# A change to a kernel

A Trainium2 kernel in raw Bass. Each change is traced through the code before it is run; then its result is given, and at the end why.

## The inputs

From the reference program:

~~~python
kernel_name = 'mk_vit_tower_d1_tok_img768_r4_bcff3e'
~~~

The reference program's inputs, by name, type and shape:

~~~text
x: float32 [128, 3, 224, 224]
L0_tok_ln1_g: float32 [768]
L0_tok_ln1_b: float32 [768]
L0_tok_W: float32 [768, 192]
L0_tok_b: float32 [192]
L0_tok_ln2_g: float32 [192]
L0_tok_ln2_b: float32 [192]
L0_attn_w_attn: float32 [192, 576]
L0_attn_b_attn: float32 [576]
L0_attn_w_proj: float32 [192, 192]
L0_attn_b_proj: float32 [192]
L0_attn_rel_emb: float32 [511, 16]
L0_ffn_g1: float32 [192]
L0_ffn_b1: float32 [192]
L0_ffn_g2: float32 [192]
L0_ffn_b2: float32 [192]
L0_ffn_Wr: float32 [192]
L0_ffn_br: float32 []
L0_ffn_Wq: float32 [192, 192]
L0_ffn_bq: float32 [192]
L0_ffn_Wk: float32 [192, 192]
L0_ffn_bk: float32 [192]
L0_ffn_Wv: float32 [192, 192]
L0_ffn_bv: float32 [192]
L0_ffn_Wo: float32 [192, 192]
L0_ffn_bo: float32 [192]
L0_ffn_Wm: float32 [192, 192]
L0_ffn_bm: float32 [192]
L0_ffn_W1: float32 [192, 768]
L0_ffn_bf1: float32 [768]
L0_ffn_W2: float32 [768, 192]
L0_ffn_bf2: float32 [192]
~~~

## The kernel

This version passes the check below. Parts that the changes do not touch are left out, as marked.

~~~python
from contextlib import ExitStack
import concourse.bass as bass
from concourse import mybir
F32 = mybir.dt.float32
F32R = mybir.dt.float32r
BF16 = mybir.dt.bfloat16
ALU = mybir.AluOpType
ACT = mybir.ActivationFunctionType
AX = mybir.AxisListType
B, C, IMG = 128, 3, 224
PS = 16
GR = IMG // PS
T = GR * GR
HT = T // 2
PD = PS * PS * C
D = 192
NH, DH = 12, 16
F = 768
# ... lines 19 to 21 left out
QH = PS // 2
KX = 2 * C * PS
NEG = -1e30
KC = ((0, 128), (128, 192))
# ... lines 26 to 36 stand in the diff
    tok_mm=1, zT_mm=1, score_mm=1, kk_mm=1, vv_mm=1, aT_mm=1, q_mm=1, k_mm=1, v_mm=1,
# ... lines 38 to 50 stand in the diff
    if second:
        return s, [(0, 1, 0), (1, 1, T)]
    return s, [(0, 0, 0), (1, 0, HT), (2, 0, 2 * HT), (2, 1, 3 * HT)]
def build(nc, ins, out):
    W = dict(ins)
    with ExitStack() as ctx:
        ctx.enter_context(nc.allow_non_contiguous_dma(reason="small weights, once"))
        def sb(name, shape, dt=F32):
# ... lines 59 to 65 stand in the diff
        tri = sb("tri", [HT, HT], BF16)
        before = sb("before", [HT, 2, T])
        notbefore = sb("notbefore", [HT, 2, T])
        slot_of = sb("slot_of", [128, 8])
        diag_of = sb("diag_of", [128, 4, DH])
        stack32 = sb("stack32", [128, SELP])
        lo_rows = sb("lo_rows", [128, 1])
        hi_half = sb("hi_half", [128, 1])
        iota32 = sb("iota32", [HT, SELP])
        ones = sb("ones", [128, 128])
        epsc = sb("epsc", [HT, 2])
        nhalf = sb("nhalf", [HT, 2])
        tokw = sb("tokw", [128, QH, D + 1])
        tok_g = sb("tok_g", [KX, QH])
        tok_bb = sb("tok_bb", [KX, QH])
        tok_bias = sb("tok_bias", [HT, D])
        ln2g = sb("ln2g", [HT, D])
        ln2b = sb("ln2b", [HT, D])
# ... lines 84 to 95 stand in the diff
        b1 = sb("b1", [128, 2])
        g2 = sb("g2", [128, 2])
# ... lines 98 to 108 left out
        fbm = sb("fbm", [HT, D])
        bf1 = sb("bf1", [128, F // 128])
# ... lines 111 to 117 stand in the diff
        var1 = sb("var1", [HT, 2])
        ve1 = sb("ve1", [HT, 2])
        rstd1 = sb("rstd1", [HT, 2])
        y_row = sb("y_row", [HT, 2, D])
        bn_y = sb("bn_y", [HT, 2, 6])
# ... lines 123 to 129 stand in the diff
        mv_a = sb("mv_a", [HT, 2, 2])
        ve3 = sb("ve3", [HT, 2])
# ... lines 132 to 140 stand in the diff
        v_sb = sb("v_sb", [128, 2, NH, 32])
        negmax = sb("negmax", [HT, 4, 2, NG])
        den = sb("den", [HT, 4, 2, NG])
        rden = sb("rden", [HT, 4, 2, NG])
        diag = sb("diag", [128, 4, 2, NG, HT])
        p0 = sb("p0", [128, NH, HT])
        p1 = sb("p1", [128, NH, T])
        pT0 = sb("pT0", [128, NH, T])
        pT1 = sb("pT1", [128, NH, HT])
# ... lines 150 to 163 left out
        cnt = sb("cnt", [HT, 2, 2])
        rank = sb("rank", [HT, 2])
# ... lines 166 to 172 stand in the diff
        sse = sb("sse", [128, 1])
        rss = sb("rss", [128, 1])
# ... lines 175 to 198 left out
        z3 = sb("z3", [HT, 2, D])
        n2T, n2Ts = nT, nTs
# ... lines 201 to 213 stand in the diff
            size = 2 * widths[name]
            raw[name] = flat[:, i * size:(i + 1) * size].rearrange("p (c w) -> p c w", c=2)
        for name, place in (("wv", nT), ("fwk", mT), ("fwv", kk)):
            raw[name] = place[:].rearrange("p c t -> p (c t)")[:, 0:2 * D].rearrange(
# ... lines 218 to 221 left out
        def after(name, image, j=None):
            k = SEMS[name]
            return image * k + (k if j is None else j)
# ... lines 225 to 244 left out
        def load(dst, src):
            loads.append((dst, src))
        xh = W["x"].rearrange("b c (h p) w -> b c p h w", p=PS)
        def load_x(eng, image):
            for s in range(2):
                for c in range(C):
                    part = (s * C + c) * PS
                    eng.dma_start(x_sb[part:part + PS, :, 0:IMG - QH * s],
                                  xh[image, c, :, :, QH * s:IMG]).then_inc(sem["x_in"], 16)
# ... lines 254 to 256 left out
        for s in range(2):
            for c in range(C):
                part = (s * C + c) * PS
# ... lines 260 to 262 left out
        for dst, name, n in ((tok_brow, "L0_tok_b", HT), (ln2g, "L0_tok_ln2_g", HT),
                             (ln2b, "L0_tok_ln2_b", HT), (bprow, "L0_attn_b_proj", HT),
                             (fbo, "L0_ffn_bo", SELP), (fbm, "L0_ffn_bm", HT),
                             (bf2, "L0_ffn_bf2", HT)):
            load(dst[:], W[name].partition_broadcast(n))
        wa = W["L0_attn_w_attn"]
        for chunk, (lo, hi) in enumerate(KC):
            size = hi - lo
            for p in (0,) if chunk == 0 else (0, 64):
# ... lines 272 to 279 left out
                load(wr[p:p + size, chunk:chunk + 1], W["L0_ffn_Wr"][lo:hi].unsqueeze(1))
            for dst, name in ((fwq, "Wq"), (fwm, "Wm"), (fwo, "Wo")):
                load(dst[0:size, chunk], W["L0_ffn_" + name][lo:hi])
            for dst, name in ((g1, "g1"), (b1, "b1"), (g2, "g2"), (b2, "b2"), (fbq, "bq"),
                              (fbk, "bk"), (fbv, "bv")):
                load(dst[0:size, chunk:chunk + 1], W["L0_ffn_" + name][lo:hi].unsqueeze(1))
        ba = W["L0_attn_b_attn"].rearrange("(j g s e) -> j s e g", j=3, g=NG, s=4)
        wpr = W["L0_attn_w_proj"].rearrange("(g s e) m -> s e g m", g=NG, s=4)
        rel = W["L0_attn_rel_emb"]
# ... lines 289 to 300 stand in the diff
        all_loaded = 16 * len(loads)
        @block.sync
        def _(sp):
            load_x(sp, 0)
            sp.wait_ge(one["zeroed"], 1)
            for dst, src in loads:
                sp.dma_start(dst, src).then_inc(one["w_in"], 16)
            def prefetch(j, image):
                sp.wait_ge(sem["tok_mm"], after("tok_mm", j))
                sp.wait_ge(sem["sq_sb"], after("sq_sb", j))
                load_x(sp, image)
            def store(j):
                sp.wait_ge(sem["out_sb"], after("out_sb", j))
                sp.dma_start(out[j].rearrange("(t p) d -> p t d", p=HT),
                             out_row[:]).then_inc(sem["out_done"], 16)
# ... lines 316 to 320 left out
            for j in range(B - 3, B):
                store(j)
# ... lines 323 to 329 stand in the diff
            gp.memset(identh[:], 0.0)
            gp.memset(tri[:], 0.0)
# ... lines 332 to 336 left out
            gp.memset(qz[:].bitcast(F32), 0.0)
            gp.memset(ones[:], 1.0)
# ... lines 339 to 345 stand in the diff
            gp.drain()
            gp.memset(x_sb[KX:128], 0.0)
# ... lines 348 to 351 left out
            def select(t, op, fill, base, mult, pattern):
                gp.affine_select(out=t, in_=t, compare_op=op, fill=fill, base=base,
                                 pattern=pattern, channel_multiplier=mult)
# ... lines 355 to 360 left out
            select(slot_of[:], ALU.is_ge, 0.0, 0, 1, [[-DH, 8]])
            select(diag_of[:], ALU.is_ge, 0.0, 0, 1, [[-32, 4], [0, DH]])
            for r in range(4):
                gp.drain()
                select(stack32[:], ALU.not_equal, 1.0, -32 * r, 1, [[-1, SELP]])
            select(slot_of[:], ALU.is_ge, 0.0, DH - 1, -1, [[DH, 8]])
# ... lines 367 to 372 stand in the diff
                gp.tensor_tensor(r, ve, nhalf[:], ALU.pow).then_inc(sem[name], 1)
            def both(t):
                return t[:].unsqueeze(1).broadcast_to([HT, 2, D])
            def step(m, n, l, head, front, back, again):
                def h1_with_bias():
                    if back:
                        gp.wait_ge(sem["h2_sb"], all_before("h2_sb", n))
                    gp.tensor_tensor(h1b[:], h1[:], both(bp), ALU.add).then_inc(sem["h1b_sb"], 1)
                def diagonals(s):
                    gp.wait_ge(sem["rden_sb"], after("rden_sb", n, s + 1))
                    gp.tensor_tensor(
                        diag[0:HT, s].rearrange("p t g i -> p (t g) i"),
                        ident[0:HT, 0:HT].unsqueeze(1).broadcast_to([HT, 2 * NG, HT]),
                        rden[:, s].rearrange("p t g -> p (t g)").unsqueeze(2).broadcast_to(
                            [HT, 2 * NG, HT]), ALU.mult).then_inc(sem["diag_sb"], 1)
                if front:
# ... lines 389 to 394 stand in the diff
                    gp.drain()
                    gp.tensor_tensor(x_sq[:, :, 0:2], x_sq[:, :, 0:2], x_sq[:, :, 2:4], ALU.add)
                    gp.drain()
                    gp.tensor_tensor(sqsum[:].unsqueeze(2), x_sq[:, :, 0:1], x_sq[:, :, 1:2],
                                     ALU.add).then_inc(sem["sqsum_sb"], 1)
                if front:
                    diagonals(0)
                if head:
                    gp.wait_ge(sem["tok_var"], after("tok_var", l))
                    rstd(var1[:], ve1[:], rstd1[:], "tok_rstd")
                if front:
                    diagonals(1)
                if head:
                    gp.wait_ge(sem["y_stat"], after("y_stat", l))
                    rstd(mv_y[:, :, 1], ve2[:], rstd2[:], "y_rstd")
                if front:
# ... lines 411 to 419 stand in the diff
                    gp.wait_ge(sem["h1_stat"], after("h1_stat", l))
                    rstd(mv_a[:, :, 1], ve3[:], rstd3[:], "h1_rstd")
                if back:
                    gp.wait_ge(sem["h3_stat"], after("h3_stat", m))
                    rstd(mv_3[:, :, 1], ve5[:], rstd5[:], "h3_rstd")
                    gp.tensor_tensor(res[:], h2b[:], h3[:], ALU.add).then_inc(sem["res_sb"], 1)
                if front:
# ... lines 427 to 441 left out
                    gp.tensor_tensor(r2, r, vr, ALU.mult).then_inc(sem["h2_rstd"], 1)
            steps(gp, step)
        @block.tensor
        def _(pe):
            mm = pe.matmul
            pe.wait_ge(one["w_in"], all_loaded)
            pe.wait_ge(one["consts_made"], 1)
            pe.wait_ge(one["w_scaled"], 1)
# ... lines 450 to 459 left out
            last.then_inc(one["w_sums"], 1)
            pe.wait_ge(one["w_ready"], 1)
# ... lines 462 to 468 left out
            def cols_to_rows(b, src, w, name):
                for t in range(2):
                    for i, (p, wpart) in enumerate(PAIRS):
                        last = mm(bank[b][0:HT, t * D:(t + 1) * D],
                                  src[:, p, HT * t:HT * t + HT], w[:, wpart],
                                  start=i == 0, stop=i == len(PAIRS) - 1)
                last.then_inc(sem[name], 1)
            def cols_to_cols(o, src, w, lo, hi):
                for i, (p, wpart) in enumerate(PAIRS):
                    last = mm(o, w[:, wpart, lo:hi], src[:, p], start=i == 0,
                              stop=i == len(PAIRS) - 1)
# ... lines 480 to 487 stand in the diff
                    pe.wait_ge(sem["z0_sb"], after("z0_sb", m))
                    rows_to_cols(5, z0, "zT_mm")
                def queries_keys_values():
                    pe.wait_ge(sem["aTs_sb"], after("aTs_sb", n))
                    if back:
                        pe.wait_ge(sem["h2_sb"], all_before("h2_sb", n))
                    group_cols(0, split["wq"], "q_mm")
                    group_cols(2, split["wk"], "k_mm")
# ... lines 496 to 519 left out
                def square_sums(b):
                    pe.wait_ge(sem["sqsum_sb"], after("sqsum_sb", l))
# ... lines 522 to 536 left out
                def bank_free(name):
# ... lines 538 to 542 left out
                    if o[0] == "S" and front:
                        pe.wait_ge(sem["probs"], after("probs", n, int(o[1:]) + 1))
                    elif o[0] == "T" and head:
                        pe.wait_ge(sem["tok_y"], after("tok_y", l))
# ... lines 547 to 549 left out
                def causal(name):
                    kind, k = name[0], int(name[1:])
# ... lines 552 to 560 stand in the diff
                        pe.wait_ge(sem["diag_sb"], after("diag_sb", n, s + 1))
                        transposes(kind, k, RING[name])
                def embed(t):
                    if t == 0:
                        bank_free("T0")
                        pe.wait_ge(sem["x_in"], after("x_in", l))
                    patches(RING["T0"], t)
                    if t == 1:
                        square_sums(RING["T0"])
                def score():
# ... lines 571 to 573 left out
                    cols_to_cols(bank[6][:, 0:T], nTs, split["wr"], 0, 128).then_inc(
# ... lines 575 to 599 left out
                def scores2():
                    pe.wait_ge(sem["qb_sb"], after("qb_sb", m))
                    if front:
                        pe.wait_ge(sem["v_sb"], after("v_sb", n))
# ... lines 604 to 607 left out
                def transposes2():
                    pe.wait_ge(sem["probs2"], after("probs2", m))
# ... lines 610 to 649 left out
                def attention():
                    pe.wait_ge(sem["pT_dve"], after("pT_dve", n))
                    pe.wait_ge(sem["pT_act"], after("pT_act", n))
# ... lines 653 to 661 left out
                def projection():
                    pe.wait_ge(sem["yT_sb"], after("yT_sb", n))
# ... lines 664 to 669 left out
                def mlp_cols():
                    pe.wait_ge(sem["z3_sb"], after("z3_sb", m))
                    rows_to_cols(6, z3, "z3_T")
# ... lines 673 to 689 left out
                def attention_cols():
                    pe.wait_ge(sem["a_sb"], after("a_sb", l))
                    if front and not back:
                        pe.wait_ge(sem["v_sb"], after("v_sb", n))
# ... lines 694 to 700 left out
                    keys_values2()
                if front:
# ... lines 703 to 711 stand in the diff
                    causal("S4")
                if head:
                    embed(1)
                if back:
                    qsel()
                if front:
                    causal("S5")
                    causal("S6")
                if back:
                    scores2()
                if front:
                    causal("S7")
                    causal("A0")
                    causal("A1")
# ... lines 726 to 733 stand in the diff
                if front:
                    causal("A3")
                    causal("B1")
                if back:
                    context2_cols()
                if front:
                    causal("A4")
                if back:
                    attn_out()
                if front:
                    causal("A5")
                if back:
                    scatter()
# ... lines 747 to 755 stand in the diff
                if head:
# ... lines 757 to 761 left out
        def _(ve):
            ve.wait_ge(one["w_in"], all_loaded)
            ve.wait_ge(one["consts_made"], 1)
            for q in range(QH):
                ve.tensor_scalar(tokw[0:KX, q, 0:D], tokraw[:, q], tok_g[:, q:q + 1], None, ALU.mult)
            ve.tensor_copy(tok_brep[:], tok_bb[:].unsqueeze(2).broadcast_to([KX, QH, HT]))
            ve.tensor_copy(bvrep[:], bv[:].unsqueeze(2).broadcast_to([128, NG, HT]))
            for chunk, (lo, hi) in enumerate(KC):
                size = hi - lo
# ... lines 771 to 783 stand in the diff
            ve.wait_ge(one["w_sums"], 1)
            for q in range(QH):
                ve.scalar_tensor_tensor(tokw[0:KX, q, 0:D], bank[0][0:KX, 0:D], -1.0 / PD,
                                        tokw[0:KX, q, 0:D], ALU.mult, ALU.add)
# ... lines 788 to 794 stand in the diff
                    ve.bn_stats(bn[:, t], src[:, t])
# ... lines 796 to 799 left out
            def normalise(dst, src, mv, r, name):
                for t in range(2):
                    last = ve.tensor_scalar(dst[:, t], src[:, t], mv[:, t, 0:1], r[:, t:t + 1],
                                            ALU.subtract, ALU.mult)
                last.then_inc(sem[name], 1)
            def split_cols(dst, src, name):
# ... lines 806 to 809 left out
                ve.tensor_tensor(dst[64:128, 2], src[0:64, 1], dst[0:64, 2].bitcast(F32),
                                 ALU.subtract).then_inc(sem[name], 1)
            def rows(b):
                return bank[b][0:HT, 0:2 * D].rearrange("p (t d) -> p t d", t=2)
            def step(m, n, l, head, front, back, again):
                def attention_cols_lo():
                    ve.wait_ge(sem["aT_sb"], after("aT_sb", l))
                    ve.tensor_tensor(aT[:, 1], bank[4][:, 0:T], aT[:, 0].bitcast(F32), ALU.subtract)
                    ve.tensor_tensor(aT[64:128, 2], bank[4][0:64, T:2 * T],
                                     aT[0:64, 2].bitcast(F32),
                                     ALU.subtract).then_inc(sem["aTs_sb"], 1)
# ... lines 821 to 842 stand in the diff
                    parts = ([(1, 0, 2, 0, T)] if k % 2 else
                             [(0, 0, 3, 0, HT), (1, 2, 1, 3 * HT, T)])
                    for t, g, gn, c0, w in parts:
                        last = ve.tensor_reduce(
                            negmax[:, s, t, g:g + gn],
                            bank[b][0:HT, c0:c0 + w * gn].rearrange("p (h w) -> p h w", w=w),
                            AX.X, ALU.max, negate=True)
                    last.then_inc(sem["rowmax"], 1)
                def transposed(name):
                    ve.wait_ge(sem["p_T"], after("p_T", n, PT.index(name) + 1))
                    ve.tensor_copy(pt_dst(name[0], int(name[1:])),
                                   bank[RING[name]][0:HT, 0:4 * HT]).then_inc(sem["pT_dve"], 1)
                def inverse_sums(s):
                    ve.wait_ge(sem["probs"], after("probs", n, 2 * s + 2))
                    ve.reciprocal(rden[:, s], den[:, s]).then_inc(sem["rden_sb"], 1)
                tok_bank = RING["T0"]
                tok = bank[tok_bank][0:HT, 0:2 * (D + 1)].rearrange("p (t d) -> p t d", t=2)
                def patch_variance():
# ... lines 861 to 865 left out
                    ve.scalar_tensor_tensor(var1[:], bank[tok_bank][0:HT, 2 * D + 2:2 * D + 4],
                                            1.0 / PD, msq1[:], ALU.mult,
                                            ALU.subtract).then_inc(sem["tok_var"], 1)
                def embedding():
                    ve.wait_ge(sem["tok_rstd"], after("tok_rstd", l))
                    for t in range(2):
                        last = ve.scalar_tensor_tensor(y_row[:, t], tok[:, t, 0:D],
                                                       rstd1[:, t:t + 1], tok_bias[:], ALU.mult,
                                                       ALU.add)
                    last.then_inc(sem["tok_y"], 1)
                    ve.drain()
# ... lines 877 to 883 stand in the diff
                def attention_input():
                    ve.wait_ge(sem["h1_rstd"], after("h1_rstd", l))
                    normalise(a_row, h1, mv_a, rstd3, "a_sb")
                def routing_scores():
                    ve.wait_ge(sem["score_mm"], after("score_mm", m))
                    ve.tensor_scalar(zrow[:], bank[6][:, 0:T], br[:], None,
                                     ALU.add).then_inc(sem["z_sb"], 1)
                def rank_tokens():
# ... lines 892 to 907 left out
                    ve.tensor_tensor(rank[:], cnt[:, 0], cnt[:, 1], ALU.add)
# ... lines 909 to 912 left out
                                                ALU.is_equal)
# ... lines 914 to 922 stand in the diff
                                     accum_out=ssum[:])
                    for chunk, (lo, hi) in enumerate(KC):
                        size = hi - lo
                        ve.tensor_tensor_reduce(scr2[0:size, chunk], nT[0:size, chunk], sig[0:size], 1.0,
                                                0.0, ALU.mult, ALU.add,
                                                pool_raw[0:size, chunk:chunk + 1])
                    ve.drain()
                    ve.tensor_scalar(sse[:], ssum[:], 1e-6, None, ALU.add)
# ... lines 931 to 944 left out
                def q_blocks():
# ... lines 946 to 949 left out
                    ve.tensor_tensor(qb1[:], qs[0:64, 1:2].broadcast_to([64, 4, SELP]),
                                     slot_of[0:64, 0:4].unsqueeze(2).broadcast_to([64, 4, SELP]),
                                     ALU.mult).then_inc(sem["qb_sb"], 1)
# ... lines 953 to 959 left out
                def context2():
                    ve.wait_ge(sem["probs2"], after("probs2", m))
# ... lines 962 to 977 left out
                def attn_out():
                    ve.wait_ge(sem["ao_mm"], after("ao_mm", m))
                    ve.tensor_tensor(ao[:], bank[6][0:SELP, 0:D], fbo[:],
                                     ALU.add).then_inc(sem["ao_sb"], 1)
# ... lines 982 to 989 left out
                def merge():
                    ve.drain()
                    ve.wait_ge(sem["scat_mm"], after("scat_mm", m))
                    ve.tensor_tensor(h3[:], rows(5), f1[:], ALU.add).then_inc(sem["h3_sb"], 1)
                    ve.drain()
                    stats(h3, bn_3, mv_3, "h3_stat")
                def mlp_input():
                    ve.wait_ge(sem["h3_rstd"], after("h3_rstd", m))
                    normalise(z3, h3, mv_3, rstd5, "z3_sb")
                def mlp_cols():
                    ve.wait_ge(sem["n2T_sb"], after("n2T_sb", m))
                    split_cols(n2Ts, n2T, "n2Ts_sb")
                def residual():
                    ve.wait_ge(sem["proj_mm"], after("proj_mm", n))
                    ve.wait_ge(sem["h1b_sb"], after("h1b_sb", n))
                    if back:
                        ve.wait_ge(sem["res_sb"], all_before("res_sb", n))
                    ve.tensor_tensor(h2[:], rows(0), h1b[:], ALU.add).then_inc(sem["h2_sb"], 1)
                    ve.drain()
                    stats(h2, bn_f, mv_f, "h2_stat")
                def routed_input():
                    ve.wait_ge(sem["h2_rstd"], after("h2_rstd", n))
                    normalise(z0, h2, mv_f, vf[:, 5], "z0_sb")
                    normalise(f0, h2, mv_f, vf[:, 1], "f0_sb")
                def output():
                    ve.wait_ge(sem["down_mm"], after("down_mm", m))
                    ve.wait_ge(sem["res_sb"], after("res_sb", m))
                    if again:
                        ve.wait_ge(sem["out_done"], all_before("out_done", m))
                    ve.tensor_tensor(out_row[:], rows(6), res[:], ALU.add).then_inc(sem["out_sb"], 1)
# ... lines 1020 to 1041 stand in the diff
                if back:
                    q_blocks()
                if front:
                    maxima(5)
                    inverse_sums(1)
                if head:
                    embedding()
# ... lines 1049 to 1055 stand in the diff
                    maxima(7)
                    transposed("A0")
# ... lines 1058 to 1067 stand in the diff
                    context2()
                if front:
                    transposed("A3")
# ... lines 1071 to 1076 left out
                    attn_out()
                if head:
# ... lines 1079 to 1087 stand in the diff
                    residual()
                    routed_input()
                if head:
                    attention_cols_lo()
                if back:
                    output()
# ... lines 1094 to 1100 stand in the diff
                    last = sc.activation(
                        dst[0:size, chunk], bank[b][0:size, chunk * width:(chunk + 1) * width],
                        ACT.Identity, bias=bias[0:size, chunk:chunk + 1],
                        scale=scale[0:size, chunk:chunk + 1] if not isinstance(scale, float)
                        else scale)
                if name:
                    last.then_inc(sem[name], 1)
            def step(m, n, l, head, front, back, again):
                def attention_cols_hi():
                    sc.wait_ge(sem["aT_mm"], after("aT_mm", l))
                    sc.copy(aT[:, 0], bank[4][:, 0:T])
                    sc.copy(aT[0:64, 2], bank[4][0:64, T:2 * T]).then_inc(sem["aT_sb"], 1)
# ... lines 1113 to 1125 stand in the diff
                        sc.wait_ge(sem["sqsum_sb"], all_before("sqsum_sb", l))
                    xv = x_sb[0:KX].rearrange("p h (w q) -> p (h w) q", q=PS)
                    sc.activation(x_sq[:], xv[:, :, 0:QH], ACT.Square).then_inc(sem["sq_sb"], 1)
                def values():
                    sc.wait_ge(sem["v_mm"], after("v_mm", n))
                    sc.copy(v_sb[0:HT, :, :, 0:DH].rearrange("p t h e -> p (t h) e"),
                            bank[4][0:HT, 0:2 * D].rearrange("p (h e) -> p h e", e=DH)
                            ).then_inc(sem["v_sb"], 1)
                def softmax(k):
                    sc.wait_ge(sem["rowmax"], after("rowmax", n, k + 1))
                    b = RING[f"S{k}"]
                    s, heads = s_unit(k)
                    for g, t, c0 in heads:
                        sc.activation((p1 if t else p0)[0:HT, 3 * s + g],
                                      bank[b][0:HT, c0:c0 + (T if t else HT)],
                                      ACT.Exp, bias=negmax[:, s, t, g:g + 1],
                                      accum_out=den[:, s, t, g:g + 1])
                    sc.drain().then_inc(sem["probs"], 1)
                def transposed(name):
                    sc.wait_ge(sem["p_T"], after("p_T", n, PT.index(name) + 1))
                    sc.copy(pt_dst(name[0], int(name[1:])),
                            bank[RING[name]][0:HT, 0:4 * HT]).then_inc(sem["pT_act"], 1)
                def exp_scores():
                    sc.wait_ge(sem["z_sb"], after("z_sb", m))
                    sc.activation(ez[:], zrow[:], ACT.Exp, scale=-1.0).then_inc(sem["expz"], 1)
# ... lines 1151 to 1156 left out
                def gathered():
                    sc.wait_ge(sem["gather_mm"], after("gather_mm", m))
                    affine_cols(nsel, 6, None, g1, b1, SELP)
                    sc.copy(selT[:], bank[6][0:SELP, 64:64 + T]).then_inc(sem["nsel_sb"], 1)
# ... lines 1161 to 1163 left out
                def softmax2():
# ... lines 1165 to 1169 left out
                    sc.drain().then_inc(sem["probs2"], 1)
# ... lines 1171 to 1175 left out
                def attention():
                    sc.wait_ge(sem["y_mm"], after("y_mm", n))
                    sc.copy(yT[:, 0:2].rearrange("p g t -> p (g t)"), bank[2][:, 0:2 * T])
                    sc.copy(yT[:, 2], bank[3][:, 0:T]).then_inc(sem["yT_sb"], 1)
                def mlp_cols():
                    sc.wait_ge(sem["z3_T"], after("z3_T", m))
                    affine_cols(n2T, 6, "n2T_sb", g2, b2)
                def gelu(j):
                    sc.wait_ge(sem["up_mm"], after("up_mm", m, j + 1))
                    for i in range(2):
                        f = 2 * j + i
# ... lines 1187 to 1196 stand in the diff
                if back:
                    exp_scores()
                if front:
                    softmax(0)
                if back:
# ... lines 1202 to 1211 stand in the diff
                if front:
                    softmax(4)
                    softmax(5)
                    softmax(6)
                if back:
                    softmax2()
                if front:
                    softmax(7)
                    transposed("A1")
# ... lines 1221 to 1231 stand in the diff
                    gelu(2)
                if head:
# ... lines 1234 to 1253 left out
~~~

## The check

Each version is built for the chip and then run in the instruction-level simulator with its race detector on. The run must end, and the outputs must be finite and agree with the reference within bounds. A version can fail by a data race, a semaphore race, a deadlock, NaN or inf, wrong values, a read of memory that it has not written, or a refusal by the build. The simulator fills memory that was never written with NaN and refuses most reads of bytes that still belong to an earlier tile.

## Change 1, to the kernel above

~~~diff
--- before.py
+++ after.py
@@ -26,11 +26,11 @@
 NG = 3
 QSCALE = DH ** -0.5
 TOPZ = 16.635532
-RING = dict(S0=0, S1=1, S2=2, S3=3, T0=0, S4=1, S5=2, S6=3, S7=1, A0=2, A1=3, B0=0, A2=1, A3=2,
+RING = dict(S0=0, S1=1, S2=2, T0=3, S3=0, S4=1, S5=2, S6=0, S7=1, A0=2, A1=3, A2=0, B0=1, A3=2,
             B1=3, A4=0, A5=1, B2=2)
 ORDER = list(RING)
 PT = [name for name in ORDER if name[0] in "AB"]
-PT_ACT = ("A1", "A2", "B1", "A5")
+PT_ACT = ("A1", "B0", "B1", "A5", "B2")
 PAIRS = ((0, 0), (0, 1), (1, 0), (2, 2), (2, 3))
 SEMS = dict(
     x_in=2 * C * 16, out_done=16,
@@ -38,13 +38,13 @@
     s_mm=8, p_T=len(PT), y_mm=1, proj_mm=1,
     gather_mm=1, qsel_mm=1, s2_mm=1, p2_T=1, ctx_mm=1, ctxT_mm=1, ao_mm=1, mix_mm=1,
     scat_mm=1, z3_T=1, up_mm=3, down_mm=1,
-    tok_var=1, tok_y=1, y_stat=1, y_norm=1, h1_stat=1, a_sb=1, aTs_sb=1, kT_sb=1,
-    qz_sb=4, rowmax=8, rden_sb=4, pT_dve=len(PT) - len(PT_ACT), h2_sb=1,
+    tok_var=1, tok_y=1, y_stat=1, y_norm=1, h1_stat=1, a_sb=1, aTs_sb=1, klo_sb=1,
+    qparts_sb=1, qz_sb=2, rowmax=8, rden_sb=4, pT_dve=len(PT) - len(PT_ACT), h2_sb=1,
     h2_stat=1, z0_sb=1, f0_sb=1, nTs_sb=1, n2Ts_sb=1, z_sb=1, sel_sb=1, mT_sb=1, qb_sb=1, max2=1, ctx_sb=1, ctxT_sb=1, ao_sb=1,
     h3_sb=1, h3_stat=1, z3_sb=1, out_sb=1,
-    sq_sb=1, aT_sb=1, qT_sb=1, v_sb=1, probs=8, pT_act=len(PT_ACT), yT_sb=1,
+    sq_sb=1, aT_sb=1, qhi_sb=1, khi_sb=1, v_sb=1, probs=8, pT_act=len(PT_ACT), yT_sb=1,
     nT_sb=1, expz=1, kk_sb=1, vv_sb=1, nsel_sb=1, qs_sb=1, probs2=1, p2T_sb=1, n2T_sb=1, gelu_sb=3,
-    sqsum_sb=1, tok_rstd=1, y_rstd=1, h1_sb=1, h1b_sb=1, diag_sb=4, h1_rstd=1, h2_rstd=1, res_sb=1, h3_rstd=1,
+    qz2_sb=2, sqsum_sb=1, tok_rstd=1, y_rstd=1, h1_sb=1, h1b_sb=1, diag_sb=4, h1_rstd=1, h2_rstd=1, res_sb=1, h3_rstd=1,
 )
 def s_unit(u):
     s, second = divmod(u, 2)
@@ -59,7 +59,7 @@
             return ctx.enter_context(nc.sbuf_tensor(name, shape, dt))
         sem = {name: ctx.enter_context(nc.semaphore(name)) for name in SEMS}
         one = {name: ctx.enter_context(nc.semaphore(name)) for name in
-               ("w_in", "consts_made", "zeroed", "w_scaled", "w_sums", "w_ready")}
+               ("w_in", "consts_made", "zeroed", "w_scaled", "w_sums", "w_ready", "p1_zeroed")}
         bank = [ctx.enter_context(nc.psum_tensor(f"bank{i}", [128, 512], F32)) for i in range(8)]
         ident = sb("ident", [128, 128])
         identh = sb("identh", [HT, HT], BF16)
@@ -84,12 +84,12 @@
         widths = dict(wq=NG * 128, wk=NG * 128, wv=D, fwk=D, fwv=D, wr=128, w1=F)
         split = {name: sb(name + "_split", [128, 4, width], F32R)
                  for name, width in widths.items()}
-        bq = sb("bq", [128, NG])
-        bqs = sb("bqs", [128, NG])
         bk = sb("bk", [128, NG])
         bv = sb("bv", [128, NG])
-        relk = sb("relk", [128, NG, T])
-        rel4 = sb("rel4", [HT, 2, 128])
+        relk = sb("relk", [128, 2, NG, T], F32R)
+        identr = sb("identr", [128, 128], F32R)
+        onesr = sb("onesr", [64, T], F32R)
+        bqparts = sb("bqparts", [64, NG * 128], F32R)
         wp = sb("wp", [128, NG, D])
         bp = sb("bp", [HT, D])
         g1 = sb("g1", [128, 2])
@@ -111,7 +111,8 @@
         w2 = sb("w2", [128, F // 128, D])
         bf2 = sb("bf2", [HT, D])
         x_sb = sb("x_sb", [128, GR, IMG])
-        x_sq = sb("x_sq", [KX, T, QH])
+        x_store = sb("x_store", [128, T * QH])
+        x_sq = x_store[0:KX].rearrange("p (t q) -> p t q", q=QH)
         sqsum = sb("sqsum", [KX, T])
         mean1 = sb("mean1", [HT, 2])
         msq1 = sb("msq1", [HT, 2])
@@ -123,7 +124,6 @@
         mv_y = sb("mv_y", [HT, 2, 2])
         ve2 = sb("ve2", [HT, 2])
         rstd2 = sb("rstd2", [HT, 2])
-        yn_row = sb("yn_row", [HT, 2, D])
         h1 = sb("h1", [HT, 2, D])
         h1b = sb("h1b", [HT, 2, D])
         bn_a = sb("bn_a", [HT, 2, 6])
@@ -132,9 +132,10 @@
         rstd3 = sb("rstd3", [HT, 2])
         a_row = sb("a_row", [HT, 2, D])
         aT = sb("aT", [128, 3, T], F32R)
-        qkp = sb("qkp", [128, 3, NG, T])
-        qT, kT, probs2 = qkp[:, 0], qkp[:, 1], qkp[:, 2]
+        qparts = sb("qparts", [128, NG, T], F32R)
+        probs2 = sb("probs2_", [128, NG, T])
         qhi = sb("qhi", [128, NG, T], F32R)
+        table_out = sb("table_out", [1, 1])
         qz = sb("qz", [128, 4, NG, T], F32R)
         khi = sb("khi", [128, NG, T], F32R)
         klo = sb("klo", [128, NG, T], F32R)
@@ -166,7 +167,6 @@
         keep = sb("keep", [HT, 2])
         sel = sb("sel", [HT, 2, SELP])
         ez = sb("ez", [128, T])
-        ez1 = sb("ez1", [128, T])
         sig = sb("sig", [128, T])
         scr2 = sb("scr2", [128, 3, T])
         ssum = sb("ssum", [128, 1])
@@ -201,13 +201,16 @@
         gstore = sb("gstore", [128, 2 * F])
         gT = gstore[:, 0:F // 128 * T].rearrange("p (f t) -> p f t", t=T)
         out_row = sb("out_row", [HT, 2, D])
-        tokraw = x_sq[:].rearrange("p t q -> p (t q)")[:, 0:QH * D].rearrange(
+        tokraw = x_store[0:KX, 0:QH * D].rearrange(
             "p (q d) -> p q d", d=D)
         tok_brep = scr[0:KX].rearrange("p a t -> p (a t)").rearrange("p (q i) -> p q i", i=HT)
-        flat = qkp[:].rearrange("p a g t -> p (a g t)")
+        flat = p1[:].rearrange("p h t -> p (h t)")
+        relb = flat[:, 2 * F:2 * F + NG * T].rearrange("p (g t) -> p g t", g=NG)
         bvrep = scr2[:].rearrange("p a t -> p (a t)")[:, 0:NG * HT].rearrange(
             "p (g i) -> p g i", g=NG)
         tok_brow, bprow = h3[:, 0], h3[:, 1]
+        rel4 = out_row[:, :, 0:128]
+        bqrow = p0[0:64].rearrange("p h t -> p (h t)")[:, 0:NG * 128]
         raw = dict(w1=gstore[:].rearrange("p (c w) -> p c w", c=2),
                    wr=qb0[:].rearrange("p h i -> p (h i)").rearrange("p (c w) -> p c w", c=2))
         for i, name in enumerate(("wq", "wk")):
@@ -289,12 +292,15 @@
         for s in range(4):
             for r in (0, DH):
                 at = 32 * s + r
-                load(bq[at:at + DH], ba[0, s])
                 load(bk[at:at + DH], ba[1, s])
                 load(rel4[1:HT, 0, at:at + DH], rel[0:HT - 1])
                 load(rel4[0:HT, 1, at:at + DH], rel[HT - 1:T - 1])
             load(bv[32 * s:32 * s + DH], ba[2, s])
             load(wp[32 * s:32 * s + DH], wpr[s])
+        for row in (0, 32):
+            for r in (0, DH):
+                load(bqrow[row:row + 1].rearrange("p (h e) -> p h e", e=32)[:, :, r:r + DH],
+                     W["L0_attn_b_attn"][0:D].rearrange("(o h e) -> o h e", o=1, e=DH))
         load(br[:], W["L0_ffn_br"].unsqueeze(0).partition_broadcast(128))
         load(bf1[:], W["L0_ffn_bf1"].rearrange("(k p) -> p k", p=128))
         load(w2[:], W["L0_ffn_W2"].rearrange("(k p) m -> p k m", p=128))
@@ -323,7 +329,7 @@
             sp.wait_ge(sem["out_done"], 16 * B)
         @block.gpsimd
         def _(gp):
-            for t in (bv, wp, rel4):
+            for t in (bv, wp, out_row, p0):
                 gp.memset(t[:], 0.0)
             gp.drain().then_inc(one["zeroed"], 1)
             gp.memset(ident[:], 0.0)
@@ -339,7 +345,7 @@
             gp.memset(epsc[:], EPS)
             gp.memset(nhalf[:], -0.5)
             gp.memset(v_sb[:], 0.0)
-            for t in (p0, p1, pT0, pT1, diag, tokw):
+            for t in (pT0, pT1, diag, tokw):
                 gp.memset(t[:], 0.0)
             gp.drain()
             gp.memset(tokw[0:KX], 1.0)
@@ -367,6 +373,8 @@
             select(diag_of[:], ALU.is_ge, 0.0, 31, -1, [[32, 4], [0, DH]])
             gp.drain().then_inc(one["consts_made"], 1)
             gp.wait_ge(one["w_ready"], 1)
+            gp.memset(p1[:], 0.0)
+            gp.drain().then_inc(one["p1_zeroed"], 1)
             def rstd(var, ve, r, name):
                 gp.tensor_tensor(ve, var, epsc[:], ALU.add)
                 gp.drain()
@@ -389,6 +397,16 @@
                     h1_with_bias()
                 if back:
                     gp.tensor_tensor(h2b[:], h2[:], both(bf2), ALU.add)
+                if front:
+                    for i in (2, 3):
+                        at = slice(32 * i, 32 * i + 32)
+                        gp.drain()
+                        if i == 2:
+                            gp.wait_ge(sem["qparts_sb"], after("qparts_sb", n))
+                        gp.tensor_tensor(qz[at, i], qparts[at].bitcast(F32),
+                                         ones[at, 0:1].unsqueeze(2).broadcast_to([32, NG, T]),
+                                         ALU.mult).then_inc(sem["qz2_sb"], 1)
+                    gp.drain()
                 if head:
                     gp.wait_ge(sem["sq_sb"], after("sq_sb", l))
                     gp.tensor_tensor(x_sq[:, :, 0:4], x_sq[:, :, 0:4], x_sq[:, :, 4:8], ALU.add)
@@ -411,9 +429,9 @@
                     diagonals(2)
                 if head:
                     gp.wait_ge(sem["y_norm"], after("y_norm", l))
-                    gp.tensor_tensor(yn_row[:], yn_row[:], both(ln2g), ALU.mult)
+                    gp.tensor_tensor(y_row[:], y_row[:], both(ln2g), ALU.mult)
                     gp.drain()
-                    gp.tensor_tensor(h1[:], yn_row[:], both(ln2b), ALU.add).then_inc(sem["h1_sb"], 1)
+                    gp.tensor_tensor(h1[:], y_row[:], both(ln2b), ALU.add).then_inc(sem["h1_sb"], 1)
                 if front:
                     diagonals(3)
                 if head:
@@ -480,8 +498,16 @@
                 return last
             def group_cols(b0, w, name):
                 for g in range(NG):
-                    last = cols_to_cols(bank[b0 + g // 2][:, (g % 2) * T:(g % 2) * T + T], aT, w,
-                                        128 * g, 128 * g + 128)
+                    o = bank[b0 + g // 2][:, (g % 2) * T:(g % 2) * T + T]
+                    for i, (p, wpart) in enumerate(PAIRS):
+                        mm(o, w[:, wpart, 128 * g:128 * g + 128], aT[:, p], start=i == 0,
+                           stop=False)
+                    if name == "q_mm":
+                        last = mm(o, bqparts[:, 128 * g:128 * g + 128], onesr[:], start=False,
+                                  stop=True)
+                    else:
+                        for part in range(2):
+                            last = mm(o, identr[:], relk[:, part, g], start=False, stop=part == 1)
                 last.then_inc(sem[name], 1)
             def step(m, n, l, head, front, back, again):
                 def routed_cols():
@@ -552,9 +578,10 @@
                     bank_free(name)
                     if kind == "S":
                         if k == 0:
-                            pe.wait_ge(sem["kT_sb"], after("kT_sb", n))
+                            pe.wait_ge(sem["klo_sb"], after("klo_sb", n))
                         if k % 2 == 0:
-                            pe.wait_ge(sem["qz_sb"], after("qz_sb", n, k // 2 + 1))
+                            by = "qz_sb" if k < 4 else "qz2_sb"
+                            pe.wait_ge(sem[by], after(by, n, k // 2 % 2 + 1))
                         scores(k, RING[name])
                     else:
                         s = (2 * k + 1 if kind == "A" else 4 * k + 3) // 3
@@ -703,9 +730,10 @@
                     causal("S0")
                     causal("S1")
                     causal("S2")
+                if head:
+                    embed(0)
+                if front:
                     causal("S3")
-                if head:
-                    embed(0)
                 if back:
                     gather()
                 if front:
@@ -726,8 +754,8 @@
                 if back:
                     transposes2()
                 if front:
+                    causal("A2")
                     causal("B0")
-                    causal("A2")
                 if back:
                     context2()
                     mix()
@@ -747,9 +775,11 @@
                 if front:
                     causal("B2")
                     attention()
+                if back:
+                    mlp_cols()
+                if front:
                     projection()
                 if back:
-                    mlp_cols()
                     up()
                     down(0)
                     down(1)
@@ -771,13 +801,21 @@
                 ve.tensor_scalar(fbqs[0:size, chunk:chunk + 1], fbq[0:size, chunk:chunk + 1], QSCALE,
                                  None, ALU.mult)
             ve.tensor_copy(raw["wr"][:], wr[:].unsqueeze(2).broadcast_to([128, 2, 128]))
-            ve.tensor_scalar(bqs[:], bq[:], QSCALE, None, ALU.mult)
+            ve.tensor_scalar(raw["wq"], raw["wq"], QSCALE, None, ALU.mult)
+            ve.tensor_scalar(bqrow, bqrow, QSCALE, None, ALU.mult)
+            ve.tensor_copy(identr[:], ident[:])
+            ve.tensor_copy(onesr[:], ones[0:64, 0:1].broadcast_to([64, T]))
+            for g in range(NG):
+                ve.tensor_copy(relb[:, g], bk[:, g:g + 1].broadcast_to([128, T]))
             ve.tensor_reduce(hi_half[:], stack32[:, 0:DH], AX.X, ALU.add)
             ve.drain().then_inc(one["w_scaled"], 1)
             ve.tensor_scalar(lo_rows[:], hi_half[:], 1.0, None, ALU.subtract)
             for name, w in raw.items():
                 ve.tensor_copy(split[name][:, 0::2], w[:])
+            ve.tensor_copy(bqparts[:], bqrow)
             ve.drain()
+            ve.tensor_tensor(bqparts[32:64], bqrow[32:64], bqparts[32:64].bitcast(F32),
+                             ALU.subtract)
             for name, w in raw.items():
                 ve.tensor_tensor(split[name][:, 1::2], w[:], split[name][:, 0::2].bitcast(F32),
                                  ALU.subtract)
@@ -788,7 +826,11 @@
             ve.tensor_tensor(tok_bias[:], bank[1][0:HT, 0:D], tok_brow[:], ALU.add)
             ve.tensor_tensor(bp[:], bank[2][0:HT, 0:D], bprow[:], ALU.add)
             for g in range(NG):
-                ve.tensor_scalar(relk[:, g], bank[3][:, 0:T], bk[:, g:g + 1], None, ALU.add)
+                ve.tensor_tensor(relb[:, g], bank[3][:, 0:T], relb[:, g], ALU.add)
+            ve.drain()
+            ve.tensor_copy(relk[:, 0], relb)
+            ve.drain()
+            ve.tensor_tensor(relk[:, 1], relb, relk[:, 0].bitcast(F32), ALU.subtract)
             ve.drain().then_inc(one["w_ready"], 1)
             def stats(src, bn, mv, name):
                 for t in range(2):
@@ -821,22 +863,26 @@
                 def routed_cols():
                     ve.wait_ge(sem["nT_sb"], after("nT_sb", m))
                     split_cols(nTs, nT, "nTs_sb")
+                def query_parts():
+                    ve.wait_ge(sem["qhi_sb"], after("qhi_sb", n))
+                    for b, g0, gn in ((0, 0, 2), (1, 2, 1)):
+                        last = ve.scalar_tensor_tensor(
+                            qparts[:, g0:g0 + gn].rearrange("p g t -> p (g t)"),
+                            qhi[:, g0:g0 + gn].rearrange("p g t -> p (g t)").bitcast(F32),
+                            lo_rows[:], bank[b][:, 0:gn * T], ALU.mult, ALU.add)
+                    last.then_inc(sem["qparts_sb"], 1)
+                    ve.drain()
                 def slot_queries(s):
-                    if s == 0:
-                        ve.wait_ge(sem["qT_sb"], after("qT_sb", n))
                     at = slice(32 * s, 32 * s + 32)
-                    ve.scalar_tensor_tensor(qz[at, s], qhi[at].bitcast(F32), lo_rows[at], qT[at],
-                                            ALU.mult, ALU.add).then_inc(sem["qz_sb"], 1)
+                    ve.tensor_copy(qz[at, s], qparts[at].bitcast(F32)).then_inc(sem["qz_sb"], 1)
                 def keys():
-                    ve.wait_ge(sem["k_mm"], after("k_mm", n))
-                    ve.tensor_tensor(kT[:, 0:2].rearrange("p g t -> p (g t)"), bank[2][:, 0:2 * T],
-                                     relk[:, 0:2].rearrange("p g t -> p (g t)"), ALU.add)
-                    ve.tensor_tensor(kT[:, 2], bank[3][:, 0:T], relk[:, 2], ALU.add)
-                    ve.drain()
-                    ve.tensor_copy(khi[:], kT[:])
-                    ve.drain()
-                    ve.tensor_tensor(klo[:], kT[:], khi[:].bitcast(F32),
-                                     ALU.subtract).then_inc(sem["kT_sb"], 1)
+                    ve.wait_ge(sem["khi_sb"], after("khi_sb", n))
+                    for b, g0, gn in ((2, 0, 2), (3, 2, 1)):
+                        last = ve.tensor_tensor(
+                            klo[:, g0:g0 + gn].rearrange("p g t -> p (g t)"), bank[b][:, 0:gn * T],
+                            khi[:, g0:g0 + gn].rearrange("p g t -> p (g t)").bitcast(F32),
+                            ALU.subtract)
+                    last.then_inc(sem["klo_sb"], 1)
                 def maxima(k):
                     ve.wait_ge(sem["s_mm"], after("s_mm", n, k + 1))
                     b, s = RING[f"S{k}"], k // 2
@@ -877,7 +923,7 @@
                     stats(y_row, bn_y, mv_y, "y_stat")
                 def embedding_normalised():
                     ve.wait_ge(sem["y_rstd"], after("y_rstd", l))
-                    normalise(yn_row, y_row, mv_y, rstd2, "y_norm")
+                    normalise(y_row, y_row, mv_y, rstd2, "y_norm")
                 def h1_stats():
                     ve.wait_ge(sem["h1_sb"], after("h1_sb", l))
                     stats(h1, bn_a, mv_a, "h1_stat")
@@ -914,9 +960,9 @@
                     last.then_inc(sem["sel_sb"], 1)
                 def sigmoid():
                     ve.wait_ge(sem["expz"], after("expz", m))
-                    ve.tensor_scalar(ez1[:], ez[:], 1.0, None, ALU.add)
-                    ve.drain()
-                    ve.reciprocal(sig[:], ez1[:])
+                    ve.tensor_scalar(ez[:], ez[:], 1.0, None, ALU.add)
+                    ve.drain()
+                    ve.reciprocal(sig[:], ez[:])
                 def pool_tokens():
                     ve.drain()
                     ve.tensor_scalar(scr2[:, 2], sig[:], 1.0, None, ALU.mult, ALU.add,
@@ -1020,22 +1066,21 @@
                 if back:
                     routed_cols()
                 if front:
+                    query_parts()
+                    slot_queries(0)
+                    slot_queries(1)
                     keys()
-                    slot_queries(0)
                 if back:
                     routing_scores()
                 if front:
-                    slot_queries(1)
                     maxima(0)
+                    maxima(1)
                 if back:
                     rank_tokens()
                 if front:
-                    maxima(1)
-                    slot_queries(2)
                     maxima(2)
-                    slot_queries(3)
+                    inverse_sums(0)
                     maxima(3)
-                    inverse_sums(0)
                     maxima(4)
                 if head:
                     patch_variance()
@@ -1049,7 +1094,6 @@
                 if front:
                     maxima(6)
                 if back:
-                    sigmoid()
                     max2()
                 if front:
                     inverse_sums(2)
@@ -1058,10 +1102,12 @@
                 if head:
                     embedding_normalised()
                 if back:
+                    sigmoid()
+                if front:
+                    inverse_sums(3)
+                    transposed("A2")
+                if back:
                     pool_tokens()
-                if front:
-                    inverse_sums(3)
-                    transposed("B0")
                 if head:
                     h1_stats()
                 if back:
@@ -1079,9 +1125,6 @@
                     attention_input()
                 if back:
                     merge()
-                if front:
-                    transposed("B2")
-                if back:
                     mlp_input()
                     mlp_cols()
                 if front:
@@ -1094,7 +1137,7 @@
             steps(ve, step)
         @block.scalar
         def _(sc):
-            sc.wait_ge(one["w_ready"], 1)
+            sc.wait_ge(one["p1_zeroed"], 1)
             def affine_cols(dst, b, name, scale, bias, width=T):
                 for chunk, (lo, hi) in enumerate(KC):
                     size = hi - lo
@@ -1113,13 +1156,18 @@
                 def routed_cols():
                     sc.wait_ge(sem["zT_mm"], after("zT_mm", m))
                     affine_cols(nT, 5, "nT_sb", g1, b1)
+                def group_hi(dst, b0, made, name):
+                    sc.wait_ge(sem[made], after(made, n))
+                    for b, g0, gn in ((b0, 0, 2), (b0 + 1, 2, 1)):
+                        last = sc.copy(dst[:, g0:g0 + gn].rearrange("p g t -> p (g t)"),
+                                       bank[b][:, 0:gn * T])
+                    last.then_inc(sem[name], 1)
                 def queries():
-                    sc.wait_ge(sem["q_mm"], after("q_mm", n))
-                    for g in range(NG):
-                        sc.activation(qT[:, g], bank[g // 2][:, (g % 2) * T:(g % 2) * T + T],
-                                      ACT.Identity, bias=bqs[:, g:g + 1], scale=QSCALE)
-                    sc.drain()
-                    sc.copy(qhi[:], qT[:]).then_inc(sem["qT_sb"], 1)
+                    group_hi(qhi, 0, "q_mm", "qhi_sb")
+                def keys():
+                    group_hi(khi, 2, "k_mm", "khi_sb")
+                def load_table(function):
+                    sc.activation(table_out[:], ones[0:1, 0:1], function)
                 def squares():
                     sc.wait_ge(sem["x_in"], after("x_in", l))
                     if front:
@@ -1187,10 +1235,13 @@
                         last = sc.activation(gT[:, f], bank[(4, 5, 7)[j]][:, T * i:T * i + T],
                                              ACT.Gelu, bias=bf1[:, f:f + 1])
                     last.then_inc(sem["gelu_sb"], 1)
+                if front:
+                    load_table(ACT.Exp)
                 if back:
                     routed_cols()
                 if front:
                     queries()
+                    keys()
                     values()
                 if head:
                     squares()
@@ -1202,10 +1253,10 @@
                     keys_values2()
                 if front:
                     softmax(1)
+                    softmax(2)
                 if back:
                     gathered()
                 if front:
-                    softmax(2)
                     softmax(3)
                 if back:
                     queries2()
@@ -1221,11 +1272,13 @@
                 if back:
                     transposed2()
                 if front:
-                    transposed("A2")
+                    transposed("B0")
                     transposed("B1")
                     transposed("A5")
+                    transposed("B2")
                     attention()
                 if back:
+                    load_table(ACT.Gelu)
                     mlp_cols()
                     gelu(0)
                     gelu(1)
~~~

### Trace

1. Hunks in order.
   - RING/ORDER: T0 moves to bank 3, S3 and S6 to bank 0, A2 to bank 0, B0 to bank 1. PT_ACT becomes A1,B0,B1,A5,B2.
   - SEMS: kT_sb and qT_sb become klo_sb, khi_sb, qhi_sb and qparts_sb; qz_sb=2, qz2_sb=2. `one` gains p1_zeroed.
   - Buffers: bq, bqs, qkp, yn_row and ez1 go. relk becomes two F32R parts. identr, onesr, bqparts, x_store, qparts, probs2_ and table_out are new. flat and relb lie in p1, rel4 in out_row, bqrow in p0.
   - Loads: bqrow rows 0 and 32.
   - gpsimd: early memset of out_row and p0, late memset of p1, qz slots 2 and 3, in-place y_row.
   - PE: biases are added by matmul in `group_cols`; waits and the order of embed(0)/S3, A2/B0 and mlp_cols/projection change.
   - DVE: setup, query_parts, keys, in-place y_row and ez, sigmoid and pool_tokens later, B2 gone.
   - ACT: start wait, group_hi, load_table, softmax(2) before gathered, B0 and B2.

2. Aliases in p1. One partition holds 12*196 = 2352 elements. raw wq and wk take 0..1535, relb takes 1536..2123. Does a memset wipe loaded weights? p1 leaves the early memset list; `gp.memset(p1[:], 0.0)` follows `gp.wait_ge(one["w_ready"], 1)`, and DVE's last reads of relb precede the drain that raises w_ready. ACT, the later writer, starts at `sc.wait_ge(one["p1_zeroed"], 1)`. Rows 98..127 are zero again before PE can see probs.

3. Aliases in p0 and out_row. Both are cleared before `zeroed`, and SP waits on it before the loads. bqrow uses 384 of 1176 columns in rows 0..63; only rows 0 and 32 receive data, the rest is zero. The DMA view is 12 heads by 16 at r=0 and 16, so column 128g+32s+r+e matches the group layout. Rows 98..127 of p0 stay zero. Rows 0..97 are overwritten by Exp only after w_ready, when bqparts is finished. rel4 is zero except where loaded, and output() writes out_row much later. The setup matmul that reads rel4 is left out; its shape is unchanged.

4. Setup arithmetic. `raw["wq"]` and bqrow are scaled by 0.25, then drained with w_scaled, then split. bqparts row 0 is the rounded bias; after a drain, rows 32:64 become value minus rounded value. A contraction over 64 rows with onesr gives hi+lo. relb = bk, then bank 3 + bk; drain; relk part 0; drain; part 1 = remainder. bk covers all 128 partitions through r=0 and 16. The drains stand at every read after write.

5. `group_cols`. Each region opens with start at i=0 and ends with stop on the bias matmul. Regions g=0 and g=1 share a bank but are finished in turn; the later start clears bits, not data. Operands: bqparts [64,128] with onesr [64,196], identr [128,128] with relk [128,196], all F32R in SBUF, output 196 columns. Legal.

6. query_parts. ACT copies banks 0 and 1 to qhi and raises qhi_sb; DVE computes qhi*lo_rows+bank, where lo_rows is 0 on hi rows and -1 on lo rows. That gives rounded q and remainder. It has one PSUM input. The drain follows before slot_queries. May S0 overwrite bank 0 while DVE still reads it? S0 waits klo_sb, raised by a later DVE instruction behind that drain. Banks 2 and 3: ACT's khi read precedes khi_sb, DVE's read precedes klo_sb.

7. Slots 2 and 3 on gpsimd. `gp.wait_ge(sem["qparts_sb"], after("qparts_sb", n))`, operands on partitions 64:96 and 96:128, SBUF only. The ones operand broadcasts [32,1,1] to [32,3,196]. PE waits: k=0 → qz_sb 1, k=2 → 2, k=4 → qz2_sb 1, k=6 → 2. Those match two increments each. Next image: gpsimd overwrites qz after having waited rden_sb 4, which follows probs 8 and so all scores. DVE overwrites qparts after maxima(6), which followed S6 and its qz2_sb wait. ACT overwrites khi and qhi after rowmax 8 of the previous image.

8. Bank 3 for T0. There is no earlier ring holder, so the printed part of bank_free names no S wait. Does embed(0) hit keys() reading bank 3? With front, S0 already waited klo_sb on the same queue. With head alone (first step), PE has passed w_ready, after relk's read. In the second step k_mm writes bank 3; aTs_sb comes from DVE after embedding(), so tok_y is past. In a full step A1 follows T0 and waits tok_y.

9. Other ring edges: S3←S0 probs 1, S4←S1 probs 2, S5←S2 probs 3, S6←S3 probs 4, S7←S4 probs 5, A0←S5 probs 6, A2←S6 probs 7, B0←S7 probs 8. Then A3←A0 and A4←A2 and B2←A3 on DVE, B1←A1 and A5←B0 on ACT. The lines that pick the count for A/B holders are left out. DVE copies A0,A2,A3 and A4 (in omitted lines, the only remaining one) for pT_dve=4; ACT copies five. PE's emission order equals PT.

10. Deadlock walk.
    - DVE: maxima 0,1, rank_tokens, maxima 2, inverse_sums(0) (probs 2), maxima 3 (S3 needs probs 1), maxima 4 (S4 needs probs 2 and gather's sel_sb, already given).
    - ACT: softmax(2) needs rowmax 3, after rank_tokens; gathered needs gather_mm, after S3, which needs only probs 1. queries2 needs qsel, which needs nsel_sb; q_blocks comes after maxima(4). No ring of waits.
    - gpsimd waits qparts_sb early, and DVE's path to it needs no gpsimd result of this step.
    - Late part: inverse_sums(3) needs probs 8, transposed A2 needs transposes2 and diag 2; pool_tokens then frees mix. PE mlp_cols needs z3_sb, DVE's mlp_input before residual. Projection needs yT_sb, which ACT gives before its own mlp_cols. It advances.

11. Moved and in-place code. Removing transposed("B2") from DVE takes its p_T wait away; ACT's pT_act now covers bank 2 before attention(). mlp_cols loses the yT_sb wait ahead of it; it writes bank 6, while ACT's yT copy reads banks 2 and 3. y_row: DVE normalises after y_rstd, gpsimd rescales after y_norm with a drain, and DVE rewrites it next image after h1_sb. ez: add, drain, reciprocal; ACT refills it after the next z_sb, later on DVE. sig is first read in printed code by pool_tokens, after the move, behind its drain.

12. table_out is written and never read; its input ones[0:1,0:1] is ready since consts_made. In the printed ACT code a softmax drain separates Exp from Gelu, and up_mm waits follow Gelu.

13. Space: qkp -7056, rel4 -1024, yn_row -1536, ez1 -784, bq/bqs -24; qparts and probs2_ +4704, relk +2352, identr +512, onesr +784, bqparts +1536, table_out a few bytes. Net slightly smaller. probs2's old columns beyond 1535 of flat were never preloaded, so losing that preload exposes no evident dependence.

14. Weighing. No fault follows from the printed lines. The riskiest access is the T0 matmul into bank 3 beside keys(); `pe.wait_ge(sem["klo_sb"], after("klo_sb", n))` at S0 closes it. Residual risk lies in omitted lines and in the F32R output on gpsimd, for which the Trainium skill does not say anything against. The forecast is a pass.

Verdict before the run: it passes the check (chance of passing: 86 in 100).

### Result

The version passed the check.

## Why change 1 passed

A near version failed with a data race:

~~~text
RaceCondition: Serialization hazard (Pool instruction with Q7 core 4 reading SBUF partitions 64-79 then Pool instruction with Q7 core 0 reading SBUF partitions 64-79): the earlier instruction is Pool instruction #57 and engine Pool is only synchronized with Pool instructions through #56 when the current instruction issues; two Q7 cores both reading, or both writing, the same 16 SBUF partitions at the same time can corrupt data and hang the Pool engine (seen on trn2 hardware). Make the Pool engine wait for the earlier instruction's completion before it issues the current one.
Earlier instruction:
[cut]
~~~

From that version to this one:

~~~diff
--- before.py
+++ after.py
@@ -399,8 +399,13 @@
                     gp.tensor_tensor(h2b[:], h2[:], both(bf2), ALU.add)
                 if front:
-                    gp.wait_ge(sem["qparts_sb"], after("qparts_sb", n))
                     for i in (2, 3):
                         at = slice(32 * i, 32 * i + 32)
-                        gp.tensor_copy(qz[at, i], qparts[at].bitcast(F32)).then_inc(sem["qz2_sb"], 1)
+                        gp.drain()
+                        if i == 2:
+                            gp.wait_ge(sem["qparts_sb"], after("qparts_sb", n))
+                        gp.tensor_tensor(qz[at, i], qparts[at].bitcast(F32),
+                                         ones[at, 0:1].unsqueeze(2).broadcast_to([32, NG, T]),
+                                         ALU.mult).then_inc(sem["qz2_sb"], 1)
+                    gp.drain()
                 if head:
                     gp.wait_ge(sem["sq_sb"], after("sq_sb", l))
~~~

The easiest place to break is the new Pool work in `step`. `at` for i=2 starts at partition 64, so by the settled count from the operand's start, core 0 takes partitions 64-79. The adds around it, on 98 or 96 rows, start at partition 0 and give 64-79 to core 4: `gp.tensor_tensor(h2b[:], h2[:], both(bf2), ALU.add)` or the add in `h1_with_bias` before, and the `x_sq` adds after.

The near version had only `gp.wait_ge(sem["qparts_sb"], after("qparts_sb", n))` in front of its copies. That awaits a DVE increment, not the completion of the Pool adds just before it. Its message names core 4 then core 0, both reading 64-79, with Pool synchronized only through #56. The earlier instruction, #57, is likely one of the adds before the copies; the pair is cut.

Here `gp.drain()` stands before i=2. The two slots, on 64-95 and 96-127, do not overlap each other, but the drain between them also orders slot 2 ahead of the `x_sq` adds on 96 rows. The trailing `gp.drain()` orders slot 3 ahead of later Pool work; the `x_sq` adds end at partition 95, while `diagonals` reads 98 rows and so reaches 96 and 97. The removal of either drain is not run. The overlap rule comes from the message; the GPSIMD page adds that consecutive Pool instructions are no barrier between cores. The change from copy to multiply by `ones` alters neither the start nor the cores.

On a chip. No chip run of this version is shown, and a pass in the simulator leaves that open.

The trace in hindsight. The forecast was right, but the real risk was not closed. Step 7 had the right instructions and partitions "64:96 and 96:128", yet tested qparts_sb, qz_sb, qz2_sb and buffer reuse. It never named the Q7 cores or the three drains. Step 14 is false in "The riskiest access is the T0 matmul into bank 3": the near run failed at the Pool reads of 64-79, which `gp.drain()` closes. Its klo_sb argument for bank 3 does hold.

Recounted and correct: 2352 and 2123 in step 2, the ring edges and four DVE copies in step 9, and step 13, where 10424 bytes go and 9888 come, a few aside. Steps 4, 9 and 13 lean partly on left-out lines. The pass settles, for the simulator, the doubt about an F32R output on gpsimd.

To carry over. When a Pool compute instruction on a slice that starts above partition 0 is put among Pool instructions that start at 0, map the Q7 cores from each start partition and look for a drain or completion wait on both sides. A wait on another engine's semaphore does not by itself order Pool against its own earlier work that the other engine has not waited for, directly or through a third.
